# A change to a kernel

A Trainium2 kernel in Tile for eight cores. Each change is traced through the code before it is run; then its result is given, and at the end why.

## The reference

~~~python
import numpy as np
import jax
import jax.numpy as jnp
def _softmax(x, axis=-1):
    return jax.nn.softmax(x, axis=axis)
def _gelu(x):
    return jax.nn.gelu(x, approximate=True)
def _silu(x):
    return jax.nn.silu(x)
def _sigmoid(x):
    return jax.nn.sigmoid(x)
def _layernorm(x, axis=-1, eps=1e-05):
    m = jnp.mean(x, axis=axis, keepdims=True)
    v = jnp.var(x, axis=axis, keepdims=True)
    return (x - m) / jnp.sqrt(v + eps)
def _scatter_add(tgt, idx, src, axis=0):
    return tgt.at[idx].add(src)
def _segment_sum(src, seg, n):
    return jax.ops.segment_sum(src, seg, n)
kernel_name = 'mk_prb_d1_jaxref_r2_24aaca'
def setup_float32(seed: int=0):
    np.random.seed(seed)
    _w = jnp.asarray
    def _L0_attn_setup():
        import jax, jax.numpy as jnp
        import numpy as np
        EMB = 512
        HEADS = 16
        HEAD_DIM = EMB // HEADS
        key = jax.random.key(0)
        ks = jax.random.split(key, 5)
        B, N = (2, 1024)
        x = jax.random.normal(ks[0], (B, N, EMB), dtype=jnp.float32)
        lim_qkv = 1.0 / np.sqrt(EMB)
        qkv_w = jax.random.uniform(ks[1], (3 * EMB, EMB), minval=-lim_qkv, maxval=lim_qkv, dtype=jnp.float32)
        qkv_b = jax.random.uniform(ks[2], (3 * EMB,), minval=-lim_qkv, maxval=lim_qkv, dtype=jnp.float32)
        proj_w = jax.random.uniform(ks[3], (EMB, EMB), minval=-lim_qkv, maxval=lim_qkv, dtype=jnp.float32)
        proj_b = jax.random.uniform(ks[4], (EMB,), minval=-lim_qkv, maxval=lim_qkv, dtype=jnp.float32)
        return {'x': x, 'qkv_w': qkv_w, 'qkv_b': qkv_b, 'proj_w': proj_w, 'proj_b': proj_b}
    _L0_attn_in = _L0_attn_setup()
    def _L0_ffn_setup():
        import jax, jax.numpy as jnp
        import numpy as np
        TOP_K = 2
        key = jax.random.key(0)
        ks = jax.random.split(key, 6)
        B, S, D, E = (8, 2048, 512, 8)
        s = 1.0 / np.sqrt(D)
        return {'x': jax.random.normal(ks[0], (B, S, D), dtype=jnp.float32), 'Wr': jax.random.normal(ks[1], (D, E), dtype=jnp.float32) * s, 'br': jnp.zeros((E,), dtype=jnp.float32), 'W1': jax.random.normal(ks[2], (E, D, D), dtype=jnp.float32) * s, 'b1': jnp.zeros((E, D), dtype=jnp.float32), 'W2': jax.random.normal(ks[3], (E, D, D), dtype=jnp.float32) * s, 'b2': jnp.zeros((E, D), dtype=jnp.float32)}
    _L0_ffn_in = _L0_ffn_setup()
    _d = {'L0_attn_x': _L0_attn_in['x'], 'L0_attn_qkv_w': _L0_attn_in['qkv_w'], 'L0_attn_qkv_b': _L0_attn_in['qkv_b'], 'L0_attn_proj_w': _L0_attn_in['proj_w'], 'L0_attn_proj_b': _L0_attn_in['proj_b'], 'L0_ffn_Wr': _L0_ffn_in['Wr'], 'L0_ffn_br': _L0_ffn_in['br'], 'L0_ffn_W1': _L0_ffn_in['W1'], 'L0_ffn_b1': _L0_ffn_in['b1'], 'L0_ffn_W2': _L0_ffn_in['W2'], 'L0_ffn_b2': _L0_ffn_in['b2']}
    _x0 = _d['L0_attn_x']
    _d['L0_attn_x'] = jax.random.normal(jax.random.fold_in(jax.random.key(0), 1), (4, 2048, 512), dtype=_x0.dtype)
    del _x0
    return _d
def reference_float32(L0_attn_x, L0_attn_qkv_w, L0_attn_qkv_b, L0_attn_proj_w, L0_attn_proj_b, L0_ffn_Wr, L0_ffn_br, L0_ffn_W1, L0_ffn_b1, L0_ffn_W2, L0_ffn_b2):
    def _L0_attn_ref(x, qkv_w, qkv_b, proj_w, proj_b):
        import jax, jax.numpy as jnp
        import numpy as np
        EMB = 512
        HEADS = 16
        HEAD_DIM = EMB // HEADS
        B, N, C = x.shape
        scale = HEAD_DIM ** (-0.5)
        qkv = jnp.einsum('bnc,dc->bnd', x, qkv_w) + qkv_b
        qkv = qkv.reshape(B, N, 3, HEADS, HEAD_DIM).transpose(2, 0, 3, 1, 4)
        q, k, v = (qkv[0], qkv[1], qkv[2])
        attn = jnp.einsum('bhqd,bhkd->bhqk', q, k) * scale
        attn = jax.nn.softmax(attn, axis=-1)
        out = jnp.einsum('bhqk,bhkd->bhqd', attn, v)
        out = out.transpose(0, 2, 1, 3).reshape(B, N, C)
        return jnp.einsum('bnc,dc->bnd', out, proj_w) + proj_b
    def _L0_ffn_ref(x, Wr, br, W1, b1, W2, b2):
        import jax, jax.numpy as jnp
        import numpy as np
        TOP_K = 2
        k = TOP_K
        scores0 = x[:, 0, :] @ Wr + br
        _, idx = jax.lax.top_k(scores0, k)
        W1g, b1g = (W1[idx], b1[idx])
        W2g, b2g = (W2[idx], b2[idx])
        h = jnp.einsum('bsd,bkde->bkse', x, W1g) + b1g[:, :, None, :]
        h = jax.nn.gelu(h, approximate=False)
        o = jnp.einsum('bkse,bkef->bksf', h, W2g) + b2g[:, :, None, :]
        return jnp.sum(o, axis=1) / k
    x = L0_attn_x
    xn = _layernorm(x, axis=-1)
    x = x + _L0_attn_ref(xn, L0_attn_qkv_w, L0_attn_qkv_b, L0_attn_proj_w, L0_attn_proj_b) + _L0_ffn_ref(xn, L0_ffn_Wr, L0_ffn_br, L0_ffn_W1, L0_ffn_b1, L0_ffn_W2, L0_ffn_b2)
    return x
_drawn_inputs = setup_float32
def setup_float32(seed=0):
    import zlib
    import numpy as np
    out = dict(_drawn_inputs(seed))
    spreads = {'L0_ffn_br': (0.0, 0.1), 'L0_ffn_b1': (0.0, 0.1), 'L0_ffn_b2': (0.0, 0.1)}
    factors = {'L0_attn_qkv_w': 3.531, 'L0_attn_qkv_b': 4.175, 'L0_attn_proj_b': 3.037}
    for name, (base, spread) in spreads.items():
        noise = np.random.default_rng([zlib.crc32(name.encode()), seed]).standard_normal(out[name].shape)
        drawn = base * np.exp(spread * noise) if base else spread * noise
        out[name] = jnp.asarray(drawn.astype(out[name].dtype))
    for name, factor in factors.items():
        out[name] = (out[name] * factor).astype(out[name].dtype)
    return out
def setup_inputs():
    return {k: jnp.asarray(v).astype(jnp.bfloat16) for k, v in setup_float32(0).items()}
def reference(**inputs):
    out = reference_float32(**{k: v.astype(jnp.float32) for k, v in inputs.items()})
    return jax.tree.map(lambda v: v.astype(jnp.bfloat16), out)
~~~

## The kernel

This version passes the check below. Lines that stand in the diff are not repeated here, as marked.

~~~python
import concourse.bass as bass
import concourse.tile as tile
from contextlib import ExitStack
from concourse import masks, mybir
F32 = mybir.dt.float32
BF16 = mybir.dt.bfloat16
I32 = mybir.dt.int32
U32 = mybir.dt.uint32
AF = mybir.ActivationFunctionType
# ... lines 10 to 15 stand in the diff
QC = 256
EPS = 1e-5
SCALE = 32 ** -0.5
GAMMA = 70.0
def input_shard_spec():
    return {"L0_attn_x": (("core_a", "core_b"), None, None)}
def kernel(tc: tile.TileContext, ins: dict, outs: list) -> None:
    nc = tc.nc
    ins = {k: v[tuple(slice(None) for _ in v.shape)] for k, v in ins.items()}
    x = ins["L0_attn_x"]
    qkv_w, qkv_b = ins["L0_attn_qkv_w"], ins["L0_attn_qkv_b"]
    proj_w, proj_b = ins["L0_attn_proj_w"], ins["L0_attn_proj_b"]
    Wr, br = ins["L0_ffn_Wr"], ins["L0_ffn_br"]
    W1, b1 = ins["L0_ffn_W1"], ins["L0_ffn_b1"]
    W2, b2 = ins["L0_ffn_W2"], ins["L0_ffn_b2"]
    out = outs[0][:, :, :].flatten_outer_dims()
    pid = nc.sync.partition_id()
    half = pid % 2
# ... lines 34 to 191 stand in the diff
            nc.vector.bn_stats(st6[:], x0r[:])
# ... lines 193 to 205 stand in the diff
            nc.vector.tensor_scalar(t1[:], t1[:], rs[:], None, op0=ALU.mult)
            sc = const.tile([1, 8], F32, name="r_sc")
            nc.vector.tensor_tensor(sc[:], t1[:], brr[:], op=ALU.add)
            mx = const.tile([1, 8], F32, name="r_mx")
            ix = const.tile([1, 8], U32, name="r_ix")
            nc.vector.max(mx[:], sc[:])
            nc.vector.max_index(ix[:], mx[:], sc[:])
            return ix
        w1t = [const.tile([128, 4, D], BF16, name=f"w1_{e}") for e in range(2)]
        w2t = [const.tile([128, 4, D], BF16, name=f"w2_{e}") for e in range(2)]
# ... lines 216 to 355 stand in the diff
~~~

## The check

Each version is built for the chip and then run in the instruction-level simulator with its race detector on. The run must end, and the outputs must be finite and agree with the reference within bounds. A version can fail by a data race, a semaphore race, a deadlock, NaN or inf, wrong values, a read of memory that it has not written, or a refusal by the build. The simulator fills memory that was never written with NaN and refuses most reads of bytes that still belong to an earlier tile. Tile gives a tile its slot at its first write; tiles of one tag take their slots in the order in which the code first writes them, while other ready work may be reordered; a deadlock over slots is found when the kernel is built. The race detector takes semaphore waits and drains, with what follows from them, as order. Queue order serves between TensorE's matmuls and transposes, except in the row-tile case below; on another engine it does not order a compute instruction's write after an earlier compute instruction's read, whatever the distance. It also counts as data races, when nothing orders them, two engines on one PSUM bank and 32-partition quadrant, reads included; two matmuls from different row tiles of one tiling mode into one bank and quadrant; and two Pool instructions in which different Q7 cores both read or both write the same 16 partitions, the cores being counted from each operand's start partition. A wait on an engine's compute instruction covers its earlier compute instructions. Most reads of SBUF or PSUM bytes last written under another tensor's name are refused, padding included.

## Change 1, to the kernel above

~~~diff
--- before.py
+++ after.py
@@ -10,6 +10,8 @@
 ALU = mybir.AluOpType
 AX = mybir.AxisListType
 ACT = mybir.EngineType.Activation
+PE = mybir.EngineType.PE
+DVE = mybir.EngineType.DVE
 PSUM = bass.MemoryType.PSUM
 D = 512
 OWN = 1024
@@ -34,158 +36,149 @@
     base_own = nc.sync.snap(half * OWN)
     base_oth = nc.sync.snap(OWN - half * OWN)
     with ExitStack() as st:
+        st.enter_context(tc.manual_schedule(engines={PE, ACT, DVE}))
         const = st.enter_context(tc.tile_pool(name="const", bufs=1))
-        work = st.enter_context(tc.tile_pool(name="work", bufs=3))
-        pp = st.enter_context(tc.tile_pool(name="pp", bufs=6))
+        work = st.enter_context(tc.tile_pool(name="work", bufs=2))
+        lnp = st.enter_context(tc.tile_pool(name="lnp", bufs=3))
+        pp = st.enter_context(tc.tile_pool(name="pp", bufs=3))
+        pap = st.enter_context(tc.tile_pool(name="pap", bufs=3))
         shp = st.enter_context(tc.tile_pool(name="shp", bufs=1))
         qp = st.enter_context(tc.tile_pool(name="qp", bufs=6))
-        xt = [const.tile([128, 2, D], BF16, name=f"x{i}") for i in range(8)]
-        def load_x(i):
-            base = base_own if i < 4 else base_oth
-            src = x[0, bass.ds(base + (i % 4) * 256, 256), :]
-            nc.sync.dma_start(out=xt[i][:], in_=src.rearrange("(t p) d -> p t d", p=128))
+        xt = [const.tile([128, 2, D], BF16, name=f"x{i}") for i in range(4)]
+        xt += [shp.tile([128, 2, D], BF16, name=f"x{i}", offset=16 * 1024 + (i - 4) * 2048) for i in range(4, 8)]
+        def load_x(eng, i, bases):
+            src = x[0, bass.ds(bases[i // 4] + (i % 4) * 256, 256), :]
+            eng.dma_start(out=xt[i][:], in_=src.rearrange("(t p) d -> p t d", p=128))
         qw_v = qkv_w.rearrange("(b p) d -> p b d", p=128)
         wraw = shp.tile([128, 12, D], BF16, name="wraw", offset=0)
         praw = shp.tile([128, 4, D], BF16, name="praw", offset=12 * 1024)
+        bases = [base_own, base_oth]
+        nc.scalar.dma_start(out=wraw[:, 4, :], in_=qw_v[:, 4, :])
         for i in range(8):
-            load_x(i)
-        for blk in (4, 0, 8):
-            nc.scalar.dma_start(out=wraw[:, blk, :], in_=qw_v[:, blk, :])
+            load_x(nc.sync, i, bases)
+        epst = const.tile([128, 1], F32, name="epst")
+        nc.gpsimd.memset(epst[:], EPS)
+        warm = const.tile([128, 1], F32, name="warm")
+        nc.scalar.activation(warm[:], epst[:], AF.Sqrt)
+        ident = const.tile([128, 128], BF16, name="ident")
+        masks.make_identity(nc, ident[:])
         qb = const.tile([128, 12], BF16, name="qb")
         nc.gpsimd.dma_start(out=qb[:], in_=qkv_b.rearrange("(b p) -> p b", p=128))
+        nc.scalar.dma_start(out=wraw[:, 0, :], in_=qw_v[:, 0, :])
+        nc.sync.dma_start(out=wraw[:, 8, :], in_=qw_v[:, 8, :])
         bvb = const.tile([128, D], BF16, name="bvb")
-        nc.gpsimd.dma_start(out=bvb[:], in_=qkv_b[1024:1536].unsqueeze(0).broadcast_to([128, D]))
+        nc.sync.dma_start(out=bvb[:], in_=qkv_b[1024:1536].unsqueeze(0).broadcast_to([128, D]))
+        x0r = const.tile([1, D], BF16, name="x0r")
+        nc.sync.dma_start(out=x0r[:], in_=x[0, 0:1, :])
+        x0c = const.tile([128, 4], BF16, name="x0c")
+        nc.sync.dma_start(out=x0c[:], in_=x[0, 0, :].rearrange("(k p) -> p k", p=128))
+        wr = const.tile([128, 4, 8], BF16, name="wr")
+        nc.sync.dma_start(out=wr[:], in_=Wr.rearrange("(k p) e -> p k e", p=128))
+        brr = const.tile([1, 8], BF16, name="brr")
+        nc.sync.dma_start(out=brr[:], in_=br.unsqueeze(0))
         for g in range(1, 4):
             for part in range(3):
-                nc.scalar.dma_start(out=wraw[:, part * 4 + g, :], in_=qw_v[:, part * 4 + g, :])
+                nc.sync.dma_start(out=wraw[:, part * 4 + g, :], in_=qw_v[:, part * 4 + g, :])
         nc.sync.dma_start(out=praw[:], in_=proj_w.rearrange("(b p) d -> p b d", p=128))
-        ident = const.tile([128, 128], BF16, name="ident")
-        masks.make_identity(nc, ident[:])
-        identf = const.tile([128, 128], F32, name="identf")
-        nc.vector.tensor_copy(identf[:], ident[:])
+        onesb = const.tile([128, 128], BF16, name="onesb")
+        nc.gpsimd.memset(onesb[:], 1.0)
         halves = const.tile([128, 32], BF16, name="halves")
         nc.gpsimd.memset(halves[:], 0.5)
-        onesb = const.tile([128, 128], BF16, name="onesb")
-        nc.gpsimd.memset(onesb[:], 1.0)
-        onesf = const.tile([4, 128], F32, name="onesf")
-        nc.gpsimd.memset(onesf[:], 1.0)
-        blk4 = const.tile([128, 4], BF16, name="blk4")
-        nc.gpsimd.memset(blk4[:], 0.0)
+        selr = const.tile([128, 128], BF16, name="selr")
+        nc.gpsimd.memset(selr[:], 0.0)
+        blk = const.tile([128, 128], BF16, name="blk")
+        nc.gpsimd.memset(blk[:], 0.0)
         for j in range(4):
-            nc.gpsimd.memset(blk4[32 * j:32 * j + 32, j:j + 1], 1.0)
-        epst = const.tile([128, 1], F32, name="epst")
-        nc.gpsimd.memset(epst[:], EPS)
+            nc.gpsimd.memset(selr[32 * j:32 * j + 1, :], 1.0)
+            nc.gpsimd.memset(blk[32 * j:32 * j + 32, 32 * j:32 * j + 32], 1.0)
+        sel3 = const.tile([3, 128], BF16, name="sel3")
+        nc.gpsimd.memset(sel3[:], 1.0)
+        nc.gpsimd.memset(sel3[0:1, :], 2.0)
         qbf = const.tile([128, 8], F32, name="qbf")
-        nc.vector.tensor_copy(qbf[:], qb[:, 0:8])
         xnT = [const.tile([128, 4, 256], BF16, name=f"xnT{i}") for i in range(8)]
-        xn = {}
-        def ln_pair(i):
-            st6 = work.tile([128, 2, 6], F32, name="st6")
-            mv = work.tile([128, 2, 2], F32, name="mv")
-            sd = work.tile([128, 2], F32, name="sd")
-            rs = work.tile([128, 2], F32, name="rs")
-            nm = work.tile([128, 2], F32, name="nm")
+        xn, mvs, sds = {}, {}, {}
+        def ln_stats(i):
+            st6 = lnp.tile([128, 2, 6], F32, name="st6")
+            mvs[i] = lnp.tile([128, 2, 2], F32, name="mv")
+            sds[i] = lnp.tile([128, 2], F32, name="sd")
             for t in range(2):
                 nc.vector.bn_stats(st6[:, t, :], xt[i][:, t, :])
-                nc.vector.bn_aggr(mv[:, t, :], st6[:, t, :])
-            nc.scalar.activation(sd[:], mv[:, :, 1], AF.Sqrt, bias=epst[:])
-            nc.vector.reciprocal(rs[:], sd[:])
-            nc.vector.scalar_tensor_tensor(nm[:], mv[:, :, 0], -1.0, rs[:], op0=ALU.mult, op1=ALU.mult)
-            xn[i] = work.tile([128, 2, D], BF16, name="xn")
+                nc.vector.bn_aggr(mvs[i][:, t, :], st6[:, t, :])
+            nc.scalar.activation(sds[i][:], mvs[i][:, :, 1], AF.Sqrt, bias=epst[:])
+        def ln_apply(i):
+            rs = lnp.tile([128, 2], F32, name="rs")
+            nm = lnp.tile([128, 2], F32, name="nm")
+            nc.vector.reciprocal(rs[:], sds[i][:])
+            nc.vector.scalar_tensor_tensor(nm[:], mvs[i][:, :, 0], -1.0, rs[:], op0=ALU.mult, op1=ALU.mult)
+            xn[i] = lnp.tile([128, 2, D], BF16, name="xn")
             nc.gpsimd.tensor_scalar(xn[i][:, 0, :], xt[i][:, 0, :], rs[:, 0:1], nm[:, 0:1], op0=ALU.mult, op1=ALU.add)
-            nc.scalar.activation(xn[i][:, 1, :], xt[i][:, 1, :], AF.Identity, bias=nm[:, 1:2], scale=rs[:, 1:2])
-        def transpose_pair(pool, i):
-            ps = pool.tile([128, 4, 256], BF16, name="m")
-            for t in range(2):
+            nc.vector.tensor_scalar(xn[i][:, 1, :], xt[i][:, 1, :], rs[:, 1:2], nm[:, 1:2], op0=ALU.mult, op1=ALU.add)
+        def transpose_pair(ps, i):
+            for t in (1, 0):
                 for k in range(4):
                     nc.tensor.transpose(ps[:, k, t * 128:t * 128 + 128], xn[i][:, t, k * 128:k * 128 + 128], ident[:])
-            nc.scalar.copy(xnT[i][:], ps[:])
+            nc.scalar.copy(xnT[i][:], ps)
         wT = const.tile([128, 12, 4, 128], BF16, name="wT")
         pT = const.tile([128, 4, D], BF16, name="pT")
-        def w_transpose(pool, blks, eng):
-            ps = pool.tile([128, 2, 4, 128], BF16, name="m")
-            for j, blk in enumerate(blks):
+        def w_transpose(ps, blks, cp):
+            ps = ps.rearrange("p (j k c) -> p j k c", j=2, k=4)
+            for j, b in enumerate(blks):
                 for k in range(4):
-                    nc.tensor.transpose(ps[:, j, k, :], wraw[:, blk, k * 128:k * 128 + 128], ident[:])
-            for j, blk in enumerate(blks):
-                (nc.scalar.copy if eng == "a" else nc.vector.tensor_copy)(wT[:, blk], ps[:, j])
-        def p_transpose(pool, k):
-            ps = pool.tile([128, D], BF16, name="m")
-            for b in range(4):
-                nc.tensor.transpose(ps[:, b * 128:b * 128 + 128], praw[:, b, k * 128:k * 128 + 128], ident[:])
-            nc.vector.tensor_copy(pT[:, k, :], ps[:])
-        QT = [[None] * 4 for c in range(4)]
-        CR = [[None] * 4 for c in range(4)]
-        KT = [[const.tile([128, 256], BF16, name=f"KT{g}_{i}") for i in range(8)] for g in range(4)]
-        V = [[const.tile([128, 2, 128], BF16, name=f"V{g}_{i}") for i in range(8)] for g in range(4)]
-        k2s = const.tile([128, 16], F32, name="k2s")
-        def q_proj(pool, c, g):
-            ps = pool.tile([128, QC], F32, name="m")
-            for k in range(4):
-                nc.tensor.matmul(ps[:], wT[:, g, k, :], xnT[c][:, k, :], start=k == 0, stop=k == 3)
-            QT[c][g] = qp.tile([128, QC], BF16, name="QT")
-            nc.vector.tensor_scalar(QT[c][g][:], ps[:], qbf[:, g:g + 1], None, op0=ALU.add)
-        knp = {}
-        def k_proj(pool, g, i):
-            ps = pool.tile([128, 256], F32, name="m")
-            for k in range(4):
-                nc.tensor.matmul(ps[:], wT[:, 4 + g, k, :], xnT[i][:, k, :], start=k == 0, stop=k == 3)
-            nc.vector.tensor_scalar(KT[g][i][:], ps[:], qbf[:, 4 + g:5 + g], None, op0=ALU.add)
-            if i == 0:
-                knp[g] = work.tile([128, 16, 4], F32, name="kn")
-            sq = work.tile([128, 256], BF16, name="sq")
-            nc.gpsimd.tensor_tensor(sq[:], KT[g][i][:], KT[g][i][:], op=ALU.mult)
-            nps = pool.tile([128, 2, 4], F32, name="m")
-            for t in range(2):
-                nc.tensor.matmul(nps[:, t, :], sq[:, t * 128:t * 128 + 128], blk4[:], start=True, stop=True)
-            nc.vector.tensor_copy(knp[g][:, 2 * i:2 * i + 2, :], nps[:])
-        def k_max(pool, g):
-            m4 = work.tile([128, 4], F32, name="m4")
-            nc.vector.tensor_reduce(m4[:], knp[g][:].rearrange("p t h -> p h t"), op=ALU.max, axis=AX.X)
-            tp = pool.tile([4, 128], F32, name="m")
-            nc.tensor.transpose(tp[:], m4[:], identf[:])
-            mm = work.tile([4, 1], F32, name="mm")
-            nc.vector.tensor_reduce(mm[:], tp[:], op=ALU.max, axis=AX.X)
-            dg = work.tile([4, 4], F32, name="dg")
-            nc.vector.tensor_scalar(dg[:], identf[0:4, 0:4], mm[:], SCALE * SCALE, op0=ALU.mult, op1=ALU.mult)
-            bp = pool.tile([128, 4], F32, name="m")
-            nc.tensor.matmul(bp[:], onesf[:], dg[:], start=True, stop=True)
-            nc.vector.tensor_copy(k2s[:, 4 * g:4 * g + 4], bp[:])
-        def q_shift(pool, c, g):
-            sq = work.tile([128, 256], BF16, name="sq")
-            nc.gpsimd.tensor_tensor(sq[:], QT[c][g][:], QT[c][g][:], op=ALU.mult)
-            nps = pool.tile([128, 2, 4], F32, name="m")
-            for t in range(2):
-                nc.tensor.matmul(nps[:, t, :], sq[:, t * 128:t * 128 + 128], blk4[:], start=True, stop=True)
-            b = work.tile([128, 2, 4], F32, name="qn")
-            nc.vector.tensor_tensor(b[:], nps[:], k2s[:, 4 * g:4 * g + 4].unsqueeze(1).broadcast_to([128, 2, 4]), op=ALU.mult)
+                    nc.tensor.transpose(ps[:, j, k, :], wraw[:, b, k * 128:k * 128 + 128], ident[:])
+            for j, b in enumerate(blks):
+                cp(wT[:, b], ps[:, j])
+        def p_transpose(ps, k0):
+            ps = ps.rearrange("p (k c) -> p k c", k=2)
+            for k in range(2):
+                for b in range(4):
+                    nc.tensor.transpose(ps[:, k, b * 128:b * 128 + 128], praw[:, b, (k0 + k) * 128:(k0 + k) * 128 + 128], ident[:])
+            nc.vector.tensor_copy(pT[:, k0:k0 + 2, :], ps)
+        QT, CR, sqq = {}, {}, {}
+        KT = [[const.tile([128, 512], BF16, name=f"KT{g}_{i}") for i in range(4)] for g in range(4)]
+        V = [[const.tile([128, 4, 128], BF16, name=f"V{g}_{i}") for i in range(4)] for g in range(4)]
+        kmx = [const.tile([128, 8], F32, name=f"kmx{g}") for g in range(4)]
+        k2 = [const.tile([128, 1], F32, name=f"k2_{g}") for g in range(4)]
+        sqk = {}
+        def q_proj(ps, c, g):
+            for k in range(4):
+                nc.tensor.matmul(ps, wT[:, g, k, :], xnT[c][:, k, :], start=k == 0, stop=k == 3)
+            QT[c, g] = qp.tile([128, QC], BF16, name="QT")
+            nc.vector.tensor_scalar(QT[c, g][:], ps, qbf[:, g:g + 1], None, op0=ALU.add)
+            sqq[c, g] = work.tile([128, QC], BF16, name="sqq")
+            nc.gpsimd.tensor_tensor(sqq[c, g][:], QT[c, g][:], QT[c, g][:], op=ALU.mult)
+        def q_shift(ps, c, g):
+            nc.tensor.matmul(ps, blk[:], sqq[c, g][:], start=True, stop=True)
+            b = work.tile([128, QC], F32, name="qn")
+            nc.vector.tensor_scalar(b[:], ps, k2[g][:], None, op0=ALU.mult)
             nc.vector.tensor_scalar(b[:].bitcast(I32), b[:].bitcast(I32), 1, None, op0=ALU.logical_shift_right)
             nc.vector.tensor_scalar(b[:].bitcast(I32), b[:].bitcast(I32), float(0x1FC00100), None, op0=ALU.add)
-            ct = work.tile([128, 2, 4, 32], BF16, name="ct")
-            nc.gpsimd.memset(ct[:], 0.0)
-            nc.vector.tensor_scalar(ct[:, :, :, 0], b[:], -1.0 / SCALE, GAMMA / SCALE, op0=ALU.mult, op1=ALU.add)
-            tp = pool.tile([128, QC], BF16, name="m")
-            for t in range(2):
-                nc.tensor.transpose(tp[:, t * 128:t * 128 + 128], ct[:, t].rearrange("p h z -> p (h z)"), ident[:])
-            CR[c][g] = qp.tile([128, QC], BF16, name="CR")
-            nc.vector.tensor_copy(CR[c][g][:], tp[:])
-        def v_proj(pool, g, i):
-            ps = pool.tile([128, 2, 128], F32, name="m")
-            for t in range(2):
+            CR[c, g] = qp.tile([128, QC], BF16, name="CR")
+            nc.vector.tensor_scalar(CR[c, g][:], b[:], -1.01 / SCALE, GAMMA / SCALE, op0=ALU.mult, op1=ALU.add)
+        def k_proj(ps, g, i, on_act=False):
+            for k in range(4):
+                nc.tensor.matmul(ps, wT[:, 4 + g, k, :], xnT[i][:, k, :], start=k == 0, stop=k == 3)
+            dst = KT[g][i // 2][:, (i % 2) * 256:(i % 2) * 256 + 256]
+            if on_act:
+                nc.scalar.activation(dst, ps, AF.Identity, bias=qbf[:, 4 + g:5 + g])
+            else:
+                nc.vector.tensor_scalar(dst, ps, qbf[:, 4 + g:5 + g], None, op0=ALU.add)
+            sqk[g, i] = work.tile([128, 256], BF16, name="sqk", bufs=4)
+            nc.gpsimd.tensor_tensor(sqk[g, i][:], dst, dst, op=ALU.mult)
+        def k_norm(ps, g, i):
+            nc.tensor.matmul(ps, blk[:], sqk[g, i][:], start=True, stop=True)
+            nc.vector.tensor_reduce(kmx[g][:, i:i + 1], ps, op=ALU.max, axis=AX.X)
+        def k_max(g):
+            nc.vector.tensor_reduce(k2[g][:], kmx[g][:], op=ALU.max, axis=AX.X)
+            nc.vector.tensor_scalar(k2[g][:], k2[g][:], SCALE * SCALE, None, op0=ALU.mult)
+        def v_proj(ps, g, i):
+            ps = ps.rearrange("p (t c) -> p t c", t=4)
+            for t in range(4):
                 for k in range(4):
-                    nc.tensor.matmul(ps[:, t, :], xnT[i][:, k, t * 128:t * 128 + 128], wT[:, 8 + g, k, :],
+                    nc.tensor.matmul(ps[:, t, :], xnT[2 * i + t // 2][:, k, (t % 2) * 128:(t % 2) * 128 + 128], wT[:, 8 + g, k, :],
                                      start=k == 0, stop=k == 3)
-            nc.vector.tensor_tensor(V[g][i][:], ps[:], bvb[:, g * 128:g * 128 + 128].unsqueeze(1).broadcast_to([128, 2, 128]),
+            nc.vector.tensor_tensor(V[g][i][:], ps, bvb[:, g * 128:g * 128 + 128].unsqueeze(1).broadcast_to([128, 4, 128]),
                                     op=ALU.add)
-        def routing(pool):
-            x0r = const.tile([1, D], BF16, name="x0r")
-            nc.gpsimd.dma_start(out=x0r[:], in_=x[0, 0:1, :])
-            x0c = const.tile([128, 4], BF16, name="x0c")
-            nc.gpsimd.dma_start(out=x0c[:], in_=x[0, 0, :].rearrange("(k p) -> p k", p=128))
-            wr = const.tile([128, 4, 8], BF16, name="wr")
-            nc.gpsimd.dma_start(out=wr[:], in_=Wr.rearrange("(k p) e -> p k e", p=128))
-            brr = const.tile([1, 8], BF16, name="brr")
-            nc.gpsimd.dma_start(out=brr[:], in_=br.unsqueeze(0))
+        def routing(ps):
             st6 = const.tile([1, 6], F32, name="r_st")
             mv = const.tile([1, 2], F32, name="r_mv")
             rs = const.tile([1, 1], F32, name="r_rs")
@@ -193,13 +186,12 @@
             nc.vector.bn_aggr(mv[:], st6[:])
             nc.scalar.activation(rs[:], mv[:, 1:2], AF.Sqrt, bias=epst[0:1, :])
             nc.vector.reciprocal(rs[:], rs[:])
-            ps = pool.tile([1, 16], F32, name="m")
-            for k in range(4):
-                nc.tensor.matmul(ps[:, 0:8], x0c[:, k:k + 1], wr[:, k, :], start=k == 0, stop=k == 3)
-            for k in range(4):
-                nc.tensor.matmul(ps[:, 8:16], onesb[:, 0:1], wr[:, k, :], start=k == 0, stop=k == 3)
+            for k in range(4):
+                nc.tensor.matmul(ps[0:1, 0:8], x0c[:, k:k + 1], wr[:, k, :], start=k == 0, stop=k == 3)
+            for k in range(4):
+                nc.tensor.matmul(ps[0:1, 8:16], onesb[:, 0:1], wr[:, k, :], start=k == 0, stop=k == 3)
             d = const.tile([1, 16], F32, name="r_d")
-            nc.vector.tensor_copy(d[:], ps[:])
+            nc.vector.tensor_copy(d[:], ps[0:1, 0:16])
             t1 = const.tile([1, 8], F32, name="r_t1")
             nc.vector.tensor_scalar(t1[:], d[:, 8:16], mv[:, 0:1], None, op0=ALU.mult)
             nc.vector.tensor_tensor(t1[:], d[:, 0:8], t1[:], op=ALU.subtract)
@@ -216,140 +208,239 @@
         b1t = [const.tile([128, 4], BF16, name=f"b1_{e}") for e in range(2)]
         b1f = [const.tile([128, 4], F32, name=f"b1f_{e}") for e in range(2)]
         brow = const.tile([3, D], BF16, name="brow")
-        sel3 = const.tile([3, 128], BF16, name="sel3")
         def load_experts(ix):
-            nc.gpsimd.memset(sel3[:], 1.0)
-            nc.gpsimd.memset(sel3[0:1, :], 2.0)
             nc.sync.dma_start(out=brow[0:1, :], in_=proj_b.unsqueeze(0))
+            rr = [nc.sync.value_load(ix[0:1, e:e + 1], min_val=0, max_val=7) for e in range(2)]
             for e in range(2):
-                r = nc.sync.value_load(ix[0:1, e:e + 1], min_val=0, max_val=7)
-                nc.sync.dma_start(out=w1t[e][:], in_=W1[bass.ds(r, 1), :, :].rearrange("o (k p) f -> p (o k) f", p=128))
-                nc.sync.dma_start(out=w2t[e][:], in_=W2[bass.ds(r, 1), :, :].rearrange("o (k p) f -> p (o k) f", p=128))
-                nc.sync.dma_start(out=b1t[e][:], in_=b1[bass.ds(r, 1), :].rearrange("o (k p) -> p (o k)", p=128))
-                nc.sync.dma_start(out=brow[1 + e:2 + e, :], in_=b2[bass.ds(r, 1), :])
+                nc.sync.dma_start(out=w1t[e][:], in_=W1[bass.ds(rr[e], 1), :, :].rearrange("o (k p) f -> p (o k) f", p=128))
+                nc.sync.dma_start(out=b1t[e][:], in_=b1[bass.ds(rr[e], 1), :].rearrange("o (k p) -> p (o k)", p=128))
+            for e in range(2):
+                nc.sync.dma_start(out=w2t[e][:], in_=W2[bass.ds(rr[e], 1), :, :].rearrange("o (k p) f -> p (o k) f", p=128))
+                nc.sync.dma_start(out=brow[1 + e:2 + e, :], in_=b2[bass.ds(rr[e], 1), :])
+        HT = [const.tile([128, 2, 2, 4, 128], BF16, name=f"HT{c}") for c in range(4)]
+        def ffn1(ps, e, h2, c):
+            ps = ps.rearrange("p (h t q) -> p h t q", h=2, t=2)
+            if h2 == 0 and c == 0:
                 nc.vector.tensor_copy(b1f[e][:], b1t[e][:])
-        HT = [const.tile([128, 4, OWN], BF16, name=f"HT{e}") for e in range(2)]
-        def ffn1(pool, e, hb, c):
-            ps = pool.tile([128, 256], F32, name="m")
-            for k in range(4):
-                nc.tensor.matmul(ps[:], w1t[e][:, k, hb * 128:hb * 128 + 128], xnT[c][:, k, :], start=k == 0, stop=k == 3)
-            nc.vector.tensor_scalar(HT[e][:, hb, c * 256:c * 256 + 256], ps[:], b1f[e][:, hb:hb + 1], None, op0=ALU.add)
-        def gelu():
-            for e in range(2):
-                for h in range(2):
-                    sl = HT[e][:, 2 * h:2 * h + 2, :]
-                    nc.scalar.activation(sl, sl, AF.Gelu)
+            for h in range(2):
+                hb = 2 * h2 + h
+                for k in range(4):
+                    nc.tensor.matmul(ps[:, h].rearrange("p t q -> p (t q)"), w1t[e][:, k, hb * 128:hb * 128 + 128], xnT[c][:, k, :],
+                                     start=k == 0, stop=k == 3)
+            for h in range(2):
+                hb = 2 * h2 + h
+                nc.vector.tensor_scalar(HT[c][:, :, e, hb, :], ps[:, h], b1f[e][:, hb:hb + 1], None, op0=ALU.add)
+        def gelu(c):
+            sl = HT[c][:].rearrange("p a b c d -> p (a b c d)")
+            nc.scalar.activation(sl, sl, AF.Gelu)
+        def res(c, t):
+            return HT[c][:, t].rearrange("p a b c -> p (a b c)").bitcast(F32)
+        def ffn2(ps, c, t, part):
+            if part == 0:
+                nc.tensor.matmul(ps, sel3[:], brow[:], start=True, stop=False)
+            for k in range(4):
+                nc.tensor.matmul(ps, HT[c][:, t, part, k, :], w2t[part][:, k, :], start=False, stop=part == 1 and k == 3)
+            if part == 1:
+                nc.vector.scalar_tensor_tensor(res(c, t), ps, 0.5, xt[c][:, t, :], op0=ALU.mult, op1=ALU.add)
         OT = [const.tile([128, 4, QC], BF16, name=f"OT{c}") for c in range(4)]
-        def attn_step(c, g, i, acc):
-            P = []
-            S = [psS.tile([128, 2, 512], F32, name="S") for _ in range(2)]
+        T2 = const.tile([128, QC], F32, name="T2")
+        nc.gpsimd.memset(T2[:], 0.0)
+        Pt, PA, S = {}, {}, {}
+        def qk(n, c, g, i):
+            S[n] = [psS.tile([128, 2, 512], F32, name="S") for _ in range(2)]
             for j in range(4):
                 sl = slice(32 * j, 32 * j + 32)
-                nc.tensor.matmul(S[j // 2][:, j % 2, :].rearrange("p (b q) -> p b q", b=2), onesb[sl, :],
-                                 CR[c][g][sl, :].unsqueeze(1).broadcast_to([32, 2, QC]),
+                nc.tensor.matmul(S[n][j // 2][:, j % 2, :].rearrange("p (b q) -> p b q", b=2), selr[sl, :],
+                                 CR[c, g][sl, :].unsqueeze(1).broadcast_to([32, 2, QC]),
                                  start=True, stop=False, skip_group_check=True)
             for kb in range(2):
                 for j in range(4):
                     sl = slice(32 * j, 32 * j + 32)
-                    nc.tensor.matmul(S[j // 2][:, j % 2, kb * 256:kb * 256 + 256],
-                                     KT[g][i][sl, kb * 128:kb * 128 + 128],
-                                     QT[c][g][sl, :], start=False, stop=True, skip_group_check=True)
+                    o = (i % 2) * 256 + kb * 128
+                    nc.tensor.matmul(S[n][j // 2][:, j % 2, kb * 256:kb * 256 + 256], KT[g][i // 2][sl, o:o + 128],
+                                     QT[c, g][sl, :], start=False, stop=True, skip_group_check=True)
+        def expo(n):
+            Pt[n] = pp.tile([128, 4, 2, QC], BF16, name="P")
             for h in range(2):
-                p = pp.tile([128, 2, 512], BF16, name="P")
-                nc.scalar.activation(p[:], S[h][:], AF.Exp, scale=SCALE)
-                P.append(p)
+                nc.scalar.activation(Pt[n][:, 2 * h:2 * h + 2].rearrange("p j b q -> p j (b q)"), S[n][h][:], AF.Exp, scale=SCALE)
+        def padd(n):
+            PA[n] = pap.tile([128, 4, QC], BF16, name="PA")
+            nc.vector.tensor_tensor(PA[n][:], Pt[n][:, :, 0, :], Pt[n][:, :, 1, :], op=ALU.add)
+        def av(n, g, i, acc):
             for kb in range(2):
-                first, last = i == 0 and kb == 0, i == 7 and kb == 1
                 for j in range(4):
-                    rhs = P[j // 2][:, j % 2, kb * 256:kb * 256 + 256]
-                    nc.tensor.matmul(acc[32 * j:32 * j + 32, 0:256], V[g][i][:, kb, 32 * j:32 * j + 32], rhs,
-                                     start=first, stop=last, skip_group_check=True)
-                for j in range(4):
-                    rhs = P[j // 2][:, j % 2, kb * 256:kb * 256 + 256]
-                    nc.tensor.matmul(acc[32 * j:32 * j + 32, 256:512], halves[:], rhs,
-                                     start=False, stop=last, skip_group_check=True)
-        def attn_end(c, g, acc):
-            rec = work.tile([128, 256], F32, name="rec")
-            nc.vector.reciprocal(rec[:], acc[:, 256:512])
-            nc.vector.tensor_tensor(OT[c][:, g, :], acc[:, 0:256], rec[:], op=ALU.mult)
-        def chunk_out(pool, c):
-            mine = work.tile([128, 2, D], BF16, name="mine")
-            for t in range(2):
-                ps = pool.tile([128, D], F32, name="m")
-                tok = slice(t * 128, t * 128 + 128)
-                n = 0
-                for e in range(2):
-                    for k in range(4):
-                        nc.tensor.matmul(ps[:], HT[e][:, k, c * 256 + t * 128:c * 256 + t * 128 + 128], w2t[e][:, k, :],
-                                         start=n == 0, stop=False)
-                        n += 1
-                nc.tensor.matmul(ps[:], sel3[:], brow[:], start=False, stop=False)
-                for k in range(4):
-                    nc.tensor.matmul(ps[:], OT[c][:, k, tok], pT[:, k, :], start=False, stop=k == 3)
-                nc.vector.scalar_tensor_tensor(mine[:, t, :], ps[:], 0.5, xt[c][:, t, :], op0=ALU.mult, op1=ALU.add)
+                    nc.tensor.matmul(acc[32 * j:32 * j + 32, 0:256], V[g][i // 2][:, (i % 2) * 2 + kb, 32 * j:32 * j + 32],
+                                     Pt[n][:, j, kb, :], start=i == 0 and kb == 0, stop=i == 7 and kb == 1, skip_group_check=True)
+        def sums(n, i, acc):
+            for j in range(4):
+                nc.tensor.matmul(acc[32 * j:32 * j + 32, 256:512], halves[:], PA[n][:, j, :],
+                                 start=False, stop=i == 7, skip_group_check=True)
+        def attn_end(c, g, acc, last=False):
+            asb = work.tile([128, 2, QC], F32, name="asb")
+            rec = work.tile([128, QC], F32, name="rec")
+            nc.vector.tensor_scalar(asb[:, 1, :], acc[:, 256:512], 1e-36, None, op0=ALU.max)
+            nc.vector.tensor_copy(asb[:, 0, :], acc[:, 0:256])
+            for h in range(2):
+                sl = slice(h * 128, h * 128 + 128)
+                nc.vector.reciprocal(rec[:, sl], asb[:, 1, sl])
+                (nc.vector if last else nc.gpsimd).tensor_tensor(OT[c][:, g, sl], asb[:, 0, sl], rec[:, sl], op=ALU.mult)
+            nc.gpsimd.tensor_tensor(T2[:], T2[:], rec[:], op=ALU.add)
+        mine = {}
+        def proj(ps, c, t):
+            if t == 0:
+                mine[c] = work.tile([128, 2, D], BF16, name="mine")
+            for k in range(4):
+                nc.tensor.matmul(ps, OT[c][:, k, t * 128:t * 128 + 128], pT[:, k, :], start=k == 0, stop=k == 3)
+            nc.vector.scalar_tensor_tensor(mine[c][:, t, :], ps, 0.5, res(c, t), op0=ALU.mult, op1=ALU.add)
+        def emit_out(c):
             ev = shp.tile([128, 8, 2 * D], BF16, name=f"ev{c}", offset=(c % 2) * 16 * 1024)
             with tc.collective(replica_groups=[list(range(8))], shared_outs=[ev[:]], sems=1) as cc:
                 (recv,) = cc.sems
-                inc = cc.remote_dma_broadcast_einops(ev[:], mine[:].rearrange("p t d -> p (t d)"), remote_sem=recv,
+                inc = cc.remote_dma_broadcast_einops(ev[:], mine[c][:].rearrange("p t d -> p (t d)"), remote_sem=recv,
                                                      repeat="R p f -> S p R f")
                 cc.wait_inc(recv, inc, acquire=[ev[:]])
             for r in range(8):
                 dst = out[r * OWN + c * 256:r * OWN + c * 256 + 256, :].rearrange("(t p) d -> p t d", p=128)
                 nc.sync.dma_start(out=dst, in_=ev[:, r, :].rearrange("p (t d) -> p t d", t=2))
-        with tc.tile_pool(name="ps0", bufs=8, space=PSUM) as ps0:
-            for i in range(8):
-                ln_pair(i)
+        with tc.tile_pool(name="ps0", bufs=2, space=PSUM) as ps0:
+            def pt_():
+                return ps0.tile([128, 4, 256], BF16, name="xT")
+            def pw_():
+                return ps0.tile([128, 1024], BF16, name="wT", bufs=1)
+            def pk_():
+                return ps0.tile([128, 256], F32, name="K")
+            def pn_():
+                return ps0.tile([128, 256], F32, name="N")
+            qbc = nc.vector.tensor_copy
+            w_transpose(pw_()[:], [4], nc.scalar.copy)
+            for i in range(11):
+                if i < 8:
+                    ln_stats(i)
                 if i == 0:
-                    w_transpose(ps0, [4, 0], "v")
-                transpose_pair(ps0, i)
-                k_proj(ps0, 0, i)
-                if i == 0:
-                    q_proj(ps0, 0, 0)
-                    w_transpose(ps0, [8], "v")
-                v_proj(ps0, 0, i)
-            ix = routing(ps0)
-            k_max(ps0, 0)
-            q_shift(ps0, 0, 0)
+                    qbc(qbf[:], qb[:, 0:8])
+                if 1 <= i < 9:
+                    ln_apply(i - 1)
+                    transpose_pair(pt_()[:], i - 1)
+                if i == 2:
+                    w_transpose(pw_()[:], [0], nc.scalar.copy)
+                    q_proj(pn_()[:], 0, 0)
+                if 2 <= i < 10:
+                    k_proj(pk_()[:], 0, i - 2, on_act=True)
+                if 3 <= i:
+                    k_norm(pn_()[:], 0, i - 3)
+            k_max(0)
+            q_shift(pn_()[:], 0, 0)
+            w_transpose(pw_()[:], [8, 1], nc.scalar.copy)
+            rt = ps0.tile([1, 512], F32, name="R", bufs=1)
+            ix = routing(rt[:])
+            nc.scalar.activation(warm[:], epst[:], AF.Exp)
             load_experts(ix)
         psS = st.enter_context(tc.tile_pool(name="psS", bufs=3, space=PSUM, reuse_waits="tile"))
-        psA = st.enter_context(tc.tile_pool(name="psA", bufs=1, space=PSUM, reuse_waits="tile"))
-        psM = st.enter_context(tc.tile_pool(name="psM", bufs=1, space=PSUM, reuse_waits="tile"))
-        with tc.manual_schedule(engines={ACT}):
-            for c in range(4):
-                for g in range(4):
-                    u = c * 4 + g
-                    acc = psA.tile([128, 512], F32, name="acc")
-                    for i in range(8):
-                        attn_step(c, g, i, acc)
-                    attn_end(c, g, acc)
-                    if u < 3:
-                        w_transpose(psM, [g + 1, 5 + g], "v")
-                        w_transpose(psM, [9 + g], "v")
-                        for i in range(8):
-                            k_proj(psM, g + 1, i)
-                        k_max(psM, g + 1)
-                        q_proj(psM, 0, g + 1)
-                        q_shift(psM, 0, g + 1)
-                        for i in range(8):
-                            v_proj(psM, g + 1, i)
-                    elif u < 15:
-                        nu = u + 1
-                        q_proj(psM, nu // 4, nu % 4)
-                        q_shift(psM, nu // 4, nu % 4)
-                    if 3 <= u <= 6:
-                        e, h2 = (u - 3) // 2, (u - 3) % 2
-                        for hb in (2 * h2, 2 * h2 + 1):
-                            for c_ in range(4):
-                                ffn1(psM, e, hb, c_)
-                    if u == 3:
-                        for k in range(4):
-                            p_transpose(psM, k)
-                    if u == 7:
-                        gelu()
-                        chunk_out(psM, 0)
-                    if u == 8:
-                        chunk_out(psM, 1)
-                    if u == 11:
-                        chunk_out(psM, 2)
-                    if u == 15:
-                        chunk_out(psM, 3)
+        psB = st.enter_context(tc.tile_pool(name="psB", bufs=1, space=PSUM, reuse_waits="tile"))
+        bank = [psB.tile([128, 512], F32, name=f"bk{i}") for i in range(2)]
+        work_q = []
+        def add(cost, due, fn, *a):
+            work_q.append((cost, due, fn, a))
+        def f32(bk, n=512):
+            return bk[:, 0:n]
+        def h_w(bk, blks):
+            w_transpose(bk[:].bitcast(BF16), blks, nc.vector.tensor_copy)
+        def h_k(bk, g, i):
+            k_proj(bk[:, 0:256], g, 2 * i)
+            k_proj(bk[:, 256:512], g, 2 * i + 1)
+        def h_n(bk, g, i):
+            k_norm(bk[:, 0:256], g, 2 * i)
+            k_norm(bk[:, 256:512], g, 2 * i + 1)
+            if i == 3:
+                k_max(g)
+        def h_q(bk, c, g):
+            q_proj(bk[:, 0:256], c, g)
+        def h_s(bk, c, g):
+            q_shift(bk[:, 0:256], c, g)
+        def h_p(bk, k0):
+            p_transpose(bk[:].bitcast(BF16), k0)
+        def add_q(c, g):
+            due = g * 4 + c
+            add(530, due, h_q, c, g)
+            add(130, due, h_s, c, g)
+        def h_f(fn):
+            return lambda bk, *a: fn(bk[:], *a)
+        f1 = [(e, h2, c) for e in range(2) for h2 in range(2) for c in range(4)]
+        for i in range(4):
+            add(1050, 0, h_f(v_proj), 0, i)
+        add_q(1, 0)
+        for g in range(4):
+            if g < 3:
+                add(530, 4 * g + 2, h_w, [4 + g + 1] if g == 0 else [4 + g + 1, g + 1])
+                for i in range(4):
+                    add(1050, 4 * g + 4, h_k, g + 1, i)
+                    if i == 1 and g < 4:
+                        add_q(2, g)
+                    if i >= 1:
+                        add(260, 4 * g + 4, h_n, g + 1, i - 1)
+                add_q(3, g)
+                add(260, 4 * g + 4, h_n, g + 1, 3)
+                add_q(0, g + 1)
+                add(260, 4 * g + 4, h_w, [8 + g + 1])
+                for i in range(4):
+                    add(1050, 4 * g + 4, h_f(v_proj), g + 1, i)
+                add_q(1, g + 1)
+            for e, h2, c in f1[:6 if g == 0 else 10]:
+                add(1050, 4 * g + 4, h_f(ffn1), e, h2, c)
+            f1 = f1[6 if g == 0 else 10:]
+            if g == 1:
+                add(530, 8, h_p, 0)
+                add(530, 8, h_p, 2)
+            if g == 3:
+                add_q(2, 3)
+                add_q(3, 3)
+        N = 128
+        order = [(c, g, i) for g in range(4) for c in range(4) for i in range(8)]
+        acc_of = lambda n: bank[(n // 8) % 2]
+        qk(0, *order[0])
+        credit = 0
+        work_q.sort(key=lambda w: w[1])
+        def run_item(u):
+            cost, due, fn, a = work_q.pop(0)
+            fn(bank[(u + 1) % 2], *a)
+            return cost
+        for n in range(N + 2):
+            u, i = n // 8, n % 8
+            if n == 64:
+                for c in range(4):
+                    gelu(c)
+                for c in range(4):
+                    for t in range(2):
+                        for part in range(2):
+                            add(1050 + 260 * (part == 0), 12 + c, h_f(ffn2), c, t, part)
+                work_q.sort(key=lambda w: w[1])
+            if n < N:
+                expo(n)
+            if 1 <= n <= N:
+                padd(n - 1)
+                av(n - 1, order[n - 1][1], order[n - 1][2], acc_of(n - 1))
+            if n >= 2:
+                sums(n - 2, order[n - 2][2], acc_of(n - 2))
+                if order[n - 2][2] == 7:
+                    c, g, _ = order[n - 2]
+                    attn_end(c, g, acc_of(n - 2), last=n - 2 == N - 1)
+                    if g == 3:
+                        if c < 3:
+                            work_q[0:0] = [(1050, 0, h_f(proj), (c, 0)), (1050, 0, h_f(proj), (c, 1)), (0, 0, lambda bk, c: emit_out(c), (c,))]
+            if n < N:
+                credit = min(credit + 620, 1200)
+                if i != 1:
+                    m = 0
+                    while work_q and m < 2 and (credit > 0 or work_q[0][1] <= u or (i == 7 and work_q[0][1] <= u + 1)):
+                        credit -= run_item(u)
+                        m += 1
+                if i == 7:
+                    while work_q and work_q[0][1] <= u + 1:
+                        credit -= run_item(u)
+            if n + 1 < N:
+                qk(n + 1, *order[n + 1])
+        while work_q:
+            run_item(N // 8 - 1)
+        for t in range(2):
+            proj(bank[t][:], 3, t)
+        emit_out(3)
~~~

### Trace

1. Inventory, in diff order.
 - Engine aliases `PE`, `DVE`; `manual_schedule(engines={PE, ACT, DVE})` over the whole body.
 - Pools: `work` 2, `pp` 3, new `lnp`, `pap` at 3. x4..x7 move to `shp` at 16 KiB.
 - DMAs are reissued. `selr`, `blk` replace `blk4`, `onesf`, `identf`.
 - Layer norm is split into stats and apply. Projections take a PSUM view. K and V tiles become 512 keys. Norms come through `blk`.
 - Routing uses `ps[0:1, ...]`. Expert loads are reordered.
 - `HT` is per chunk, and its bytes are reused as an F32 residual by `res`.
 - Attention becomes `qk`, `expo`, `padd`, `av`, `sums`, `attn_end`. `T2` is new.
 - `ps0` has tags xT, wT, K, N, R. Afterwards come `psS` (3 slots) and `psB` (two fixed banks).
 - A build-time work list, `work_q`, places side work in `bank[(u + 1) % 2]`.

2. PSUM space. In `ps0`, xT is 4*256*2 = 2048 B with 2 slots, wT 1, K 2, N 2, R 1: 8 banks. Later, S is 4 KiB by 3 = 6 banks, plus `bk0`, `bk1`: 8. Both totals fit exactly.

3. SBUF space. The printed const tiles come to roughly 116 KiB (KT, V, xnT, the expert weights and HT 16 KiB each, wT 12, OT 8, x 8, pT 4, T2 and small ones). work is 15 KiB, lnp about 6.5, pp 12, pap 6, qp 6, shp 32. That is near 194 KiB against about 208 usable, so not close enough to need bytes.

4. Are new names written before they are read? `qbf` is filled by `qbc(qbf[:], qb[:, 0:8])` at i = 0, and the first `k_proj` comes at i = 2. `T2` gets a memset. `wT[0]` is transposed at i = 2, just ahead of `q_proj`. The `kmx[0]` columns 0..7 are filled by i = 10, ahead of `k_max(0)`. Block 8 of wT is transposed before the queued `v_proj`. Nothing is missing.

5. Could slots deadlock under fixed order? `expo(n)` takes the P slot of n-3, whose `av` and `padd` were issued at step n-2. `qk(n+1)` takes S tiles 2n+2 and 2n+3 over slots of tiles 2n-1 and 2n, read by `expo(n-1)` and `expo(n)`, both issued earlier. The `sqk` order k0, k1, n0, k2, n1, k3, n2, n3 uses at most 4 live slots. QT tile 7 replaces unit 0's, long finished by then. No cycle shows.

6. Row tiles: in `qk`, head j uses `S[n][j // 2][:, j % 2, :]`, one 2 KiB bank per j, so within one `qk` different row tiles do not share a bank; a later `qk` takes a slot only after `expo` has read it. The `selr` rows outside 32j are zero, so K = 32 against `CR` adds only the row 32j of the block. This is sound.

7. Pool memsets: `selr[:]` then `selr[32 * j:32 * j + 1, :]` put different cores on the same partitions. These are write-after-write pairs on one tile, which the framework tracks and orders with semaphores.

8. The shared banks. `acc_of(n)` is `bank[(n // 8) % 2]`; side work uses `bank[(u + 1) % 2]`. Is the other bank free whenever side work runs? The attention pipeline lags: at n, `av` serves n-1 and `sums` serves n-2.
 - n = 8 (u = 1, i = 0): `av(7)` writes `bank[0]`, `sums(6)` writes `bank[0]`. Side work's bank is `bank[(1 + 1) % 2]` = `bank[0]`.
 - n = 9 (i = 1): `sums(7)` writes `bank[0]`, then `attn_end` reads it.
 So unit 0's accumulator stays live across step 8. The guard is `if i != 1:`, which shuts out step 9, not step 8. Does any item actually run at step 8?

9. The list after the sort begins: v0..v3 (due 0, cost 1050), q(1,0) 530 and s(1,0) 130 (due 1), h_w[5] 530, q(2,0) 530, s(2,0) 130 (due 2). Credit by hand:
 - n = 0: 620; v0 and v1 run as due 0 <= 0; -1480.
 - n = 1: -860, guarded.
 - n = 2: -240; v2 and v3 run; -2340.
 - n = 3, 4, 5: -1720, -1100, -480; head due is 1, nothing runs.
 - n = 6: 140 > 0; q(1,0); -390.
 - n = 7: 230; s(1,0) leaves 100; h_w[5] leaves -430; the head q(2,0) has due 2 > 1, so the drain loop stops.
 - n = 8: 190 > 0, i = 0 passes the guard: `run_item(1)` runs q(2,0) in `bank[0]`.

10. Effect. `h_q` calls `q_proj(bk[:, 0:256], ...)`, whose first matmul has `start=k == 0`. It overwrites columns 0..255, which hold unit 0's finished P·V sums for all 128 partitions. By the Trainium skill's PSUM page, a first matmul clears the written bits of the whole 2 KiB bank in the quadrants it writes, so columns 256..511 lose their bits too. At n = 9, `sums(7)` with `start=False` then overwrites the partial denominators instead of adding, keeping only block 7. `attn_end(0, 0, ...)` divides Q-projection values by that. Unit 0's OT is wrong.

11. Could another order rescue it? PE and DVE follow code order under `manual_schedule`, and the skill's TensorE page says matmuls complete in program order. Both writes go to the same tile `bk0`, so no slot wait or stale-name refusal interferes, and dependences are ordered: no race arises. `q_proj` carries no `skip_group_check`, but the `av` group over 0..255 has had its `stop`; the open sums used the skip. Whether a group check objects to that is not shown.

12. Does it become NaN instead? The denominators are clamped by `1e-36`, and block 7's sum is positive anyway. Q values are finite. Where other items such as `ffn1` hit at i = 0, a negative sum would be clamped and give up to 1e36 times modest values, below the fp32 limit in ordinary cases. Finite wrong numbers are far likelier.

13. Remaining place: `ffn2` splits parts 0 and 1 into two items accumulating in one bank. If part 0 falls at the end of u and part 1 in u + 1, the bank changes, and part 1 would no longer add to part 0's sums. `proj` and `emit_out` reuse bytes only after `w_transpose` and `p_transpose` items are due; nothing further opens.

14. Weighing. The overwrite at n = 8 is fixed when the kernel is built and occurs on every schedule, for unit 0 and for later units whose step 0 runs an item. The attention scores are sharp and that branch sizeable, so the outputs should leave the bounds. A group check or an overflow are lesser possibilities. The forecast is that the run ends with finite, wrong outputs.

Verdict before the run: it gives wrong values (chance of passing: 4 in 100).

### Result

The version gave wrong values.

~~~text
AssertionError: relative error 9.364869e+35 > 2e-2
assert 9.364869364961661e+35 < 0.02
~~~

## Trying a fix

Steps 8 to 10 found it: items at i = 0 overwrite the finished unit's live bank. Where a negative value clamps to 1e-36, its reciprocal explains 9.364869e+35 against 2e-2. Step 0 must be shut, except n = 0, which supplies V. Step 13's splittable `ffn2` pair needs fusing.

~~~diff
--- before.py
+++ after.py
@@ -366,4 +366,7 @@
         def h_f(fn):
             return lambda bk, *a: fn(bk[:], *a)
+        def h_ffn2(bk, c, t):
+            for part in range(2):
+                ffn2(bk[:], c, t, part)
         f1 = [(e, h2, c) for e in range(2) for h2 in range(2) for c in range(4)]
         for i in range(4):
@@ -412,6 +415,5 @@
                 for c in range(4):
                     for t in range(2):
-                        for part in range(2):
-                            add(1050 + 260 * (part == 0), 12 + c, h_f(ffn2), c, t, part)
+                        add(2360, 12 + c, h_ffn2, c, t)
                 work_q.sort(key=lambda w: w[1])
             if n < N:
@@ -430,5 +432,5 @@
             if n < N:
                 credit = min(credit + 620, 1200)
-                if i != 1:
+                if n == 0 or i > 1:
                     m = 0
                     while work_q and m < 2 and (credit > 0 or work_q[0][1] <= u or (i == 7 and work_q[0][1] <= u + 1)):
~~~

Side work now starts at i = 2, after `attn_end` has read the bank. At n = 0 the items v0 and v1 still precede `av(0)`; v2 and v3 run at n = 2, before `av(4)` at n = 5. The drain at i = 7 keeps later deadlines, and fused `ffn2` stays in one bank. No space is added. The remaining risk is a slot cycle under the shifted list or a fault that the huge error hid; a pass is likely. Chance of passing: 85 in 100.

The patched version passed the check.

The run confirms the cause and cures it; the patched version was not run on a chip. It gives up side work at i = 0 of units 1 to 15. "Step 0 must be shut" is too strong: `bank[u % 2]` is free there. "needs fusing" is false for the failing version, whose credits drain each pair whole at n = 95, 103, 111 and 119. No run tested that hunk alone.

## Why change 1 failed

The rule comes from the code: a unit's accumulator stays live until the lagging `sums` and `attn_end`, one step after the next unit's step 0, so side work must not write its bank before then. Before the change, `acc` came from `psA` and side work from `psM`, so they never shared a tile.

A chip would be harmed as well: the overwrite lies in program order.

The trace in hindsight. The forecast was right, for the right cause. Steps 8 to 10 decided it. The credits recount as written: 140 before q(1,0), 230 before s(1,0), 190 before q(2,0) at n = 8. One example in step 12 is off: by the same credits `ffn1` never runs at i = 0. Items that do hit there include `h_k` at n = 16 and `v_proj` at n = 24. The last matmul group of `h_k` leaves bits set in columns 256..511 and that of `v_proj` in columns 384..511, so `sums` can add to a negative value there. Step 12's "up to 1e36 times modest values" fits the size of the error and settles its doubt over NaN. The result also closes step 11's doubt about a group check, since the version was built and ran.

Step 11's claim of code order under `manual_schedule` rested on the builder. Step 13's `ffn2` suspicion was a guess, with no credits run. Carried on, the failing version's credits let no pair straddle a bank change. The patched version fuses each pair, which rules the split out by construction.

To carry over. When side work borrows the bank that a pipelined accumulator is said to have left, run the index formula at the first steps of the next unit, against the lagging last write and read. A guard on one step does not cover its neighbour.
